# Start-up of the layer-norm and first weight pair: direct block products in place of the seven-product scheme, with new transpose banks and schedule

A Trainium2 kernel in raw Bass for eight cores, reviewed for correctness before it was run.

## The reference

~~~python
import numpy as np
import jax
import jax.numpy as jnp
def _softmax(x, axis=-1):
    return jax.nn.softmax(x, axis=axis)
def _gelu(x):
    return jax.nn.gelu(x, approximate=True)
def _silu(x):
    return jax.nn.silu(x)
def _sigmoid(x):
    return jax.nn.sigmoid(x)
def _layernorm(x, axis=-1, eps=1e-5):
    m = jnp.mean(x, axis=axis, keepdims=True)
    v = jnp.var(x, axis=axis, keepdims=True)
    return (x - m) / jnp.sqrt(v + eps)
def _scatter_add(tgt, idx, src, axis=0):
    return tgt.at[idx].add(src)
def _segment_sum(src, seg, n):
    return jax.ops.segment_sum(src, seg, n)
kernel_name = 'mk_prb_d1_jaxref_2048_968005'
def setup_inputs(seed: int = 0):
    np.random.seed(seed)
    _w = jnp.asarray
    def _L0_attn_setup():
        import jax, jax.numpy as jnp
        import numpy as np
        HIDDEN = 2048
        INTER = 4096
        KCONV = 4096
        DT_RANK = 128
        SSM_N = 16
        B_SZ, SEQ = (2, 4096)
        key = jax.random.key(seed)
        ks = jax.random.split(key, 8)
        s = 0.02
        return {'hidden_states': jax.random.normal(ks[0], (B_SZ, SEQ, HIDDEN), jnp.float32), 'W_in': jax.random.normal(ks[1], (2 * INTER, HIDDEN), jnp.float32) * s, 'conv_w': jax.random.normal(ks[2], (INTER, KCONV), jnp.float32) * s, 'W_x': jax.random.normal(ks[3], (DT_RANK + 2 * SSM_N, INTER), jnp.float32) * s, 'W_dt': jax.random.normal(ks[4], (INTER, DT_RANK), jnp.float32) * s, 'b_dt': jax.random.normal(ks[5], (INTER,), jnp.float32) * s, 'D': jnp.ones((INTER,), jnp.float32), 'W_out': jax.random.normal(ks[6], (HIDDEN, INTER), jnp.float32) * s}
    _L0_attn_in = _L0_attn_setup()
    def _L0_ffn_setup():
        import jax, jax.numpy as jnp
        import numpy as np
        B, P = (32, 256)
        DIMS = [2048, 4096, 4096, 2048]
        key = jax.random.key(seed)
        ks = jax.random.split(key, 7)
        def lin(k, fan_out, fan_in):
            s = 1.0 / np.sqrt(fan_in)
            return jax.random.uniform(k, (fan_out, fan_in), jnp.float32, -s, s)
        return {'classifier_input': jax.random.normal(ks[0], (B, P, DIMS[0]), jnp.float32), 'W1': lin(ks[1], DIMS[1], DIMS[0]), 'b1': jax.random.uniform(ks[2], (DIMS[1],), jnp.float32, -0.02, 0.02), 'W2': lin(ks[3], DIMS[2], DIMS[1]), 'b2': jax.random.uniform(ks[4], (DIMS[2],), jnp.float32, -0.02, 0.02), 'W3': lin(ks[5], DIMS[3], DIMS[2]), 'b3': jax.random.uniform(ks[6], (DIMS[3],), jnp.float32, -0.02, 0.02)}
    _L0_ffn_in = _L0_ffn_setup()
    _d = {
        "L0_attn_hidden_states": _L0_attn_in["hidden_states"],
        "L0_attn_W_in": _L0_attn_in["W_in"],
        "L0_attn_conv_w": _L0_attn_in["conv_w"],
        "L0_attn_W_x": _L0_attn_in["W_x"],
        "L0_attn_W_dt": _L0_attn_in["W_dt"],
        "L0_attn_b_dt": _L0_attn_in["b_dt"],
        "L0_attn_D": _L0_attn_in["D"],
        "L0_attn_W_out": _L0_attn_in["W_out"],
        "L0_ffn_W1": _L0_ffn_in["W1"],
        "L0_ffn_b1": _L0_ffn_in["b1"],
        "L0_ffn_W2": _L0_ffn_in["W2"],
        "L0_ffn_b2": _L0_ffn_in["b2"],
        "L0_ffn_W3": _L0_ffn_in["W3"],
        "L0_ffn_b3": _L0_ffn_in["b3"],
    }
    _x0 = _d["L0_attn_hidden_states"]
    _d["L0_attn_hidden_states"] = jax.random.normal(jax.random.fold_in(jax.random.key(seed), 1), (1, 8192, 2048), dtype=_x0.dtype)
    del _x0
    return _d
def reference(L0_attn_hidden_states, L0_attn_W_in, L0_attn_conv_w, L0_attn_W_x, L0_attn_W_dt, L0_attn_b_dt, L0_attn_D, L0_attn_W_out, L0_ffn_W1, L0_ffn_b1, L0_ffn_W2, L0_ffn_b2, L0_ffn_W3, L0_ffn_b3):
    def _L0_attn_ref(hidden_states, W_in, conv_w, W_x, W_dt, b_dt, D, W_out):
        import jax, jax.numpy as jnp
        import numpy as np
        HIDDEN = 2048
        INTER = 4096
        KCONV = 4096
        DT_RANK = 128
        SSM_N = 16
        B_SZ, SEQ = (2, 4096)
        xz = jnp.einsum('bsh,ih->bsi', hidden_states, W_in)
        x, z = jnp.split(xz, 2, axis=-1)
        x = jnp.einsum('bsk,ik->bsi', x, conv_w)
        x_proj = jnp.einsum('bsi,pi->bsp', x, W_x)
        delta_raw = x_proj[..., :DT_RANK]
        B = x_proj[..., DT_RANK:DT_RANK + SSM_N]
        C = x_proj[..., DT_RANK + SSM_N:]
        delta = jax.nn.softplus(jnp.einsum('bsr,ir->bsi', delta_raw, W_dt))
        y = x * D
        z = jax.nn.silu(z)
        return jnp.einsum('bsi,hi->bsh', y * z, W_out)
    def _L0_ffn_ref(classifier_input, W1, b1, W2, b2, W3, b3):
        import jax, jax.numpy as jnp
        import numpy as np
        B, P = (32, 256)
        DIMS = [2048, 4096, 4096, 2048]
        x = classifier_input
        x = jax.nn.relu(jnp.einsum('bpd,hd->bph', x, W1) + b1)
        x = jax.nn.relu(jnp.einsum('bpd,hd->bph', x, W2) + b2)
        out = jnp.einsum('bpd,od->bpo', x, W3) + b3
        return out
    x = L0_attn_hidden_states
    xn = _layernorm(x, axis=-1)
    x = x + _L0_attn_ref(xn, L0_attn_W_in, L0_attn_conv_w, L0_attn_W_x, L0_attn_W_dt, L0_attn_b_dt, L0_attn_D, L0_attn_W_out) + _L0_ffn_ref(xn, L0_ffn_W1, L0_ffn_b1, L0_ffn_W2, L0_ffn_b2, L0_ffn_W3, L0_ffn_b3)
    return x
~~~

## The kernel before

This version passed the check below.

Parts that the change does not touch are left out, as marked.

~~~python
import numpy as np
import ml_dtypes
from contextlib import ExitStack
import concourse.bass as bass
import concourse.mybir as mybir
from concourse.bass_utils import run_bass_kernel_spmd
F32 = mybir.dt.float32
F16 = mybir.dt.float16
BF16 = mybir.dt.bfloat16
AF = mybir.ActivationFunctionType
ALU = mybir.AluOpType
HID = 2048
INTER = 4096
SEQ = 8192
N_CORES = 8
TC = SEQ // N_CORES
NT = TC // 128
TH = 512
NPAIR = 16
NCH = 4
CW = 256
NRING = 7
BLK = {"11": 0, "22": 1, "12": 2, "21": 3}
FM = [
    dict(w="WX", nk=8, kind="copy", dst="X1S", src=None),
    dict(w="WZ", nk=8, kind="silu", dst="ZS", src=None),
    dict(w="W1", nk=8, kind="relu", bcol=0, dst="H1S", src=None),
    dict(w="WC", nk=16, kind="gate", dst="GS", src="X1S"),
    dict(w="W2", nk=16, kind="relu", bcol=32, dst="H2S", src="H1S"),
]
TM = [
    dict(w="WO", src="GS"),
    dict(w="W3", src="H2S"),
]
class Ctr:
    def __init__(self, name):
        self.name = name
        self.v = 0
        self.h = None
class Line:
    def __init__(self):
        self.ops = []
        self.met = {}
    def need(self, *toks):
        for t in toks:
            if t is None:
                continue
            c, v = t
            if self.met.get(c, 0) < v:
                self.met[c] = v
                self.ops.append(lambda e, c=c, v=v: e.wait_ge(c.h, v))
    def do(self, fn, c=None, n=1):
        if c is None:
            self.ops.append(fn)
            return None
        c.v += n
        self.ops.append(lambda e: fn(e).then_inc(c.h, n))
        return (c, c.v)
def build_program():
    nc = bass.Bass("TRN2", target_bir_lowering=False)
    dram = {}
    def din(name, shape, dt):
        dram[name] = nc.dram_tensor(name, shape, dt, kind="ExternalInput")
    din("X", [TC, HID], F32)
    for st in FM:
        din(st["w"], [128, NPAIR * 4 * st["nk"] * 128], F16)
    for st in TM:
        din(st["w"], [128, NCH * 4 * 16 * CW], F16)
    din("CONST", [128, 97], F32)
    din("IDH", [128, 128], BF16)
    din("BB3", [128, HID], F32)
    dram["OUT"] = nc.dram_tensor("OUT", [TC, HID], F32, kind="ExternalOutput")
    for name in ("X1S", "ZS", "H1S", "GS", "H2S"):
        dram[name] = nc.dram_tensor(name, [128, 4 * 16 * TH], BF16, kind="Internal")
    sp, pool, pe, dve, act = Line(), Line(), Line(), Line(), Line()
    ctrs = []
    def ctr(name):
        c = Ctr(name)
        ctrs.append(c)
        return c
    c_pe, c_act, c_dve, c_pool = ctr("pe"), ctr("act"), ctr("dve"), ctr("pool")
    c_wr = [ctr(f"wr{i}") for i in range(12)]
    c_wo = [ctr(f"wo{i}") for i in range(9)]
    c_xl = [ctr(f"xl{i}") for i in range(NT)]
    c_k = [ctr(f"k{i}") for i in range(2)]
    c_st = [ctr(f"st{i}") for i in range(3)]
    c_zl = [ctr(f"zl{i}") for i in range(3)]
    c_fl = [ctr(f"fl{i}") for i in range(7)]
# ... lines 89 to 94 left out
    with ExitStack() as ctx:
        def sb(name, cols, dt):
            return ctx.enter_context(nc.sbuf_tensor(name, [128, cols], dt))
        sF = sb("sF", 7 * 8192, BF16)
        sW = sb("sW", 9 * 4096, F16)
        sM = sb("sM", 5120, F32)
        sST = sb("sST", NT * 32, F32)
        sCN = sb("sCN", 97, F32)
        sID = sb("sID", 128, BF16)
        ps = [ctx.enter_context(nc.psum_tensor(f"ps{b}", [128, 512], F32)) for b in range(8)]
        for c in ctrs:
            c.h = ctx.enter_context(nc.semaphore(c.name))
# ... lines 107 to 113 left out
        def fbuf(i):
            return sM[:, 1024 + i * 512:1024 + (i + 1) * 512]
        def stg(i, q=None):
            ap = sM[:, 2048 + i * 1024:2048 + (i + 1) * 1024].bitcast(BF16)
            return ap if q is None else ap[:, q * 512:(q + 1) * 512]
        def ring(i):
            return sM[:, 1024 + i * 512:1024 + (i + 1) * 512]
        def b3_at(half):
            c0 = 1024 + NRING * 512 + half * CW
            return sM[:, c0:c0 + CW].unsqueeze(1).broadcast_to([128, 2, CW])
        def by_tiles(ap):
            return ap.rearrange("p (b i) -> p b i", b=2)
        tk_cn = act.do(lambda e: e.dma_start(sCN[:], dram["CONST"][:]), c_k[0], 16)
        tk_id = act.do(lambda e: e.dma_start(sID[:], dram["IDH"][:]), c_k[1], 16)
        def xt(j):
            if j < 6:
                return f_f32(4 + j // 2, j % 2)
            return sW[:, (j - 2) * 4096:(j - 1) * 4096].bitcast(F32)
        def xtm(j):
            return sM[:, (j % 4) * 1024:(j % 4 + 1) * 1024].bitcast(BF16)
        tk_x = {}
        tk_norm = {}
        def load_x(j):
            tk_x[j] = sp.do(lambda e: e.dma_start(xt(j), dram["X"][j * 128:(j + 1) * 128, :]),
                            c_xl[j], 16)
        pairs = [(si, p) for si in range(len(FM)) for p in range(NPAIR)]
        NG = len(pairs)
        gran = [None] * 18
        tk_wr = {}
        raw_at = {}
        def raw_base(g):
            nk = FM[pairs[g][0]]["nk"]
            return (g % 6) * 4096 if nk == 8 else ((g - 48) % 3) * 8192
        holder = [None] * 12
        next_w = [0]
        def load_ready(upto, ahead):
            while next_w[0] < min(NG, upto + 1 + ahead):
                g = next_w[0]
                n4 = 4 * FM[pairs[g][0]]["nk"] * 128
                places = range(raw_base(g) // 2048, (raw_base(g) + n4) // 2048)
                if any(holder[x] is not None and holder[x] > upto for x in places):
                    return
                load_w(g)
                for x in places:
                    holder[x] = g
                next_w[0] += 1
        def load_w(g):
            si, p = pairs[g]
            st = FM[si]
            nk = st["nk"]
            n = nk * 128
            base = raw_base(g)
            raw_at[g] = base
            g0, gn = base // 2048, 4 * n // 2048
            ci = 2 * (base // 4096)
            toks = [None, None]
            for a in ((1, 0) if g == 0 else (0, 1)):
                sp.need(*[gran[x] for x in range(g0 + a * gn // 2, g0 + (a + 1) * gn // 2)])
                c0 = (p * 4 + 2 * a) * n
                toks[a] = sp.do(
                    lambda e, a=a, c0=c0, base=base, n=n, w=st["w"]:
                    e.dma_start(sW[:, base + 2 * a * n:base + (2 * a + 2) * n],
                                dram[w][:, c0:c0 + 2 * n]),
                    c_wr[ci + a], 16)
            tk_wr[g] = toks
        def w_at(g, m):
            n = FM[pairs[g][0]]["nk"] * 128
            if m in (3, 7, 6, 4):
                c0 = raw_at[g] + {3: 0, 7: 1, 6: 2, 4: 3}[m] * n
            else:
                c0 = 24576 + (g % 2) * 6144 + {5: 0, 2: 1, 1: 2}[m] * 2048
            return c0, n
        tk_w = {}
        def w_op(line, c, out, a, b, sub):
            return line.do(lambda e: e.tensor_tensor(out, a, b, ALU.subtract if sub else ALU.add), c)
        def w_sum(g, m):
            c0, n = w_at(g, m)
            raw = [sW[:, raw_at[g] + i * n:raw_at[g] + (i + 1) * n] for i in range(4)]
            out = sW[:, c0:c0 + n]
            a, b, sub = {5: (0, 1, False), 2: (2, 3, False), 1: (0, 3, False),
                         6: (2, 0, True), 7: (1, 3, True)}[m]
            dve.need(tk_wr[g][0] if m == 5 else None, tk_wr[g][1] if m != 5 else None)
            if m in (5, 2, 1):
                dve.need(gran[c0 // 2048])
            else:
                dve.need(tk_w[(g, {6: 2, 7: 5}[m])], tk_w[(g, 1)])
            tk_w[(g, m)] = w_op(dve, c_dve, out, raw[a], raw[b], sub)
        form = {}
        form_tok = {}
        rawblk = {}
        def f_sum(si, m, out, a, b, sub, dt, nchunk, n, toks):
            got = []
            w = n // nchunk
# ... lines 207 to 210 left out
            form[(si, m)] = out
            form_tok[(si, m)] = got
        tk_pe = {}
        def product(key, si, m, bank, g, extra):
            st = FM[si]
            nk = st["nk"]
            c0, _ = w_at(g, m)
            rhs = form[(si, m)]
            ftok = form_tok[(si, m)]
            per = nk // len(ftok)
            if m in (3, 4):
                pe.need(tk_wr[g][0 if m == 3 else 1])
            else:
                pe.need(tk_w[(g, m)])
            pe.need(*extra)
            first = m in (5, 2, 1)
            for k in range(nk):
                if k % per == 0:
                    pe.need(ftok[k // per])
                last = k == nk - 1
                def mm(e, k=k, st0=(first and k == 0), last=last):
                    return e.matmul(ps[bank][:], sW[:, c0 + k * 128:c0 + (k + 1) * 128],
                                    rhs[:, k * TH:(k + 1) * TH], start=st0, stop=last,
                                    skip_group_check=True)
                tk = pe.do(mm, c_pe if last else None)
            tk_pe[key] = tk
        for j in range(NT):
            load_x(j)
        load_ready(-1, 4)
        tk_rstd, tk_evac, bank_tok = {}, {}, {}
        TRB = {(0, 0): 0, (0, 1): 1, (1, 0): 2, (1, 1): 3, (2, 0): 4, (2, 1): 5, (3, 0): 6, (3, 1): 7,
               (4, 1): 0, (5, 1): 1, (7, 1): 2, (4, 0): 3, (6, 1): 4, (5, 0): 5, (6, 0): 6, (7, 0): 7}
        evac_of = {}
        def stats_dve(j):
            sbase = j * 32
            dve.need(tk_x[j])
            for q in range(4):
                t = dve.do(lambda e, q=q: e.bn_stats(sST[:, sbase + q * 6:sbase + q * 6 + 6],
                                                     xt(j)[:, q * 512:(q + 1) * 512]), c_dve)
            dve.need(t)
            return dve.do(lambda e: e.bn_aggr(sST[:, sbase + 24:sbase + 26],
                                              sST[:, sbase:sbase + 24]), c_dve)
        def rstd_act(j, tok):
            sbase = j * 32
            act.need(tok, tk_cn)
            t = act.do(lambda e: e.activation(sST[:, sbase + 26:sbase + 27], sST[:, sbase + 25:sbase + 26],
                                              AF.Ln, bias=sCN[:, 96:97], scale=1.0), c_act)
            act.need(t)
            tk_rstd[j] = act.do(lambda e: e.activation(sST[:, sbase + 27:sbase + 28],
                                                       sST[:, sbase + 26:sbase + 27],
                                                       AF.Exp, bias=0.0, scale=-0.5), c_act)
        def norm(j, line, c):
            sbase = j * 32
            line.need(tk_rstd[j], tk_x[j])
            if j >= 4:
                line.need(tk_tr[j - 4])
            tk_norm[j] = line.do(lambda e: e.tensor_scalar(
                xtm(j), xt(j), sST[:, sbase + 24:sbase + 25], sST[:, sbase + 27:sbase + 28],
                ALU.subtract, ALU.mult), c)
        def norm_halves(j):
            sbase = j * 32
            for q in (1, 0):
                dve.need(tk_rstd[j], tk_x[j], tk_tr[j - 4])
                tk_norm[j] = dve.do(lambda e, q=q: e.tensor_scalar(
                    xtm(j)[:, q * 1024:(q + 1) * 1024], xt(j)[:, q * 1024:(q + 1) * 1024],
                    sST[:, sbase + 24:sbase + 25], sST[:, sbase + 27:sbase + 28],
                    ALU.subtract, ALU.mult), c_dve)
                tk_half[(j, q)] = tk_norm[j]
        def negmean_dve(j):
            sbase = j * 32
            dve.need(tok_a[j])
            tk_neg[j] = dve.do(lambda e: e.tensor_scalar(
                sST[:, sbase + 29:sbase + 30], sST[:, sbase + 24:sbase + 25], -1.0, None, ALU.mult), c_dve)
        def nmr_act(j):
            sbase = j * 32
            act.need(tk_rstd[j], tk_neg[j])
            tk_nmr[j] = act.do(lambda e: e.activation(
                sST[:, sbase + 28:sbase + 29], sST[:, sbase + 29:sbase + 30], AF.Copy, bias=0.0,
                scale=sST[:, sbase + 27:sbase + 28]), c_act)
        def norm_act(j):
            sbase = j * 32
            act.need(tk_nmr[j], tk_x[j])
            if j >= 4:
                act.need(tk_tr[j - 4])
            tk_norm[j] = act.do(lambda e: e.activation(
                xtm(j), xt(j), AF.Identity, bias=sST[:, sbase + 28:sbase + 29],
                scale=sST[:, sbase + 27:sbase + 28]), c_act)
        tok_a = {}
        tk_nmr = {}
        tk_neg = {}
        tk_half = {}
        tk_tr = {}
        tr_tok = {}
        def transposes(j, qs=None):
            pe.need(tk_id)
            for q in qs or ((0, 1) if j < 4 else (1, 0)):
                pe.need(tk_half.get((j, q), tk_norm[j]))
                b = TRB[(j, q)]
                pe.need(bank_tok.get(b))
                view = ps[b][:].bitcast(BF16)
                for kk in range(8):
                    k = q * 8 + kk
                    tok = pe.do(lambda e, k=k, kk=kk, view=view: e.transpose(
                        view[:, kk * 128:(kk + 1) * 128],
                        xtm(j)[:, k * 128:(k + 1) * 128], sID[:]), c_pe if kk == 7 else None)
                tr_tok[(j, q)] = (b, tok)
            tk_tr[j] = tok
        XN = {"22": (0, 0), "11": (0, 4096), "12": (2, 0), "21": (2, 4096)}
        def evac_tr(j, q, line):
            b, tok = tr_tok[(j, q)]
            blk = f"{q + 1}{j // 4 + 1}"
            s, lo = XN[blk]
            dst = f_at(s, F16, lo, 4096).rearrange("p (k t) -> p k t", k=8)[:, :, (j % 4) * 128:(j % 4 + 1) * 128]
            src = ps[b][:].bitcast(BF16).rearrange("p (k t) -> p k t", k=8)
            if line is dve:
                dve.need(tok)
                t = dve.do(lambda e: e.tensor_copy(dst, src), c_dve)
            else:
                act.need(tok)
                t = act.do(lambda e: e.activation(dst, src, AF.Copy, bias=0.0, scale=1.0), c_act)
            bank_tok[b] = evac_of[(j, q)] = t
            tk_evac.setdefault(blk, []).append(t)
        xn = {b: f_at(s, F16, lo, 4096) for b, (s, lo) in XN.items()}
        OUT1, OUT3, OUT4 = f_at(3, F16, 0, 4096), f_at(1, F16, 0, 4096), f_at(1, F16, 4096, 4096)
        def by_tile(ap, t):
            return ap.rearrange("p (k t) -> p k t", k=8)[:, :, t * 128:(t + 1) * 128]
        def tile_form(m, t):
            out, a, b, sub = {1: (OUT1, "11", "22", False), 3: (OUT3, "12", "22", True)}[m]
            dve.need(evac_of[(t, 0)] if m == 1 else evac_of[(t + 4, 0)], evac_of[(t + 4, 1)])
            tok = w_op(dve, c_dve, by_tile(out, t), by_tile(xn[a], t), by_tile(xn[b], t), sub)
            form[(0, m)], form_tok[(0, m)] = out, [tok]
        def S(j):
            tok_a[j] = stats_dve(j)
        def N(j):
            norm(j, dve, c_dve)
        def N_act(j):
            nmr_act(j)
            norm_act(j)
        def R(j):
            rstd_act(j, tok_a[j])
        def E(j, q, line=act):
            evac_tr(j, q, line)
        S(0)
        R(0)
        S(1)
        R(1)
        N(0)
        transposes(0)
        S(2)
        negmean_dve(2)
        N(1)
        transposes(1)
        E(0, 0)
        E(0, 1)
        R(2)
        N_act(2)
        transposes(2)
        S(3)
        E(1, 0)
        R(3)
        norm(3, pool, c_pool)
        E(1, 1)
        E(2, 0)
        S(4)
        negmean_dve(4)
        R(4)
        N_act(4)
        transposes(4)
        S(5)
        negmean_dve(5)
        R(5)
        N_act(5)
        S(6)
        negmean_dve(6)
        R(6)
        N_act(6)
        E(2, 1, dve)
        transposes(3)
        transposes(5)
        S(7)
        E(3, 0, dve)
        R(7)
        E(4, 1)
        E(5, 1)
        norm_halves(7)
        w_sum(0, 2)
        transposes(6)
        E(6, 1)
        transposes(7, (1,))
        E(7, 1)
        gran[8] = gran[9] = tk_norm[6]
        gran[10] = gran[11] = tk_norm[7]
        load_ready(-1, 5)
        w_sum(0, 5)
        w_sum(1, 2)
        w_sum(1, 5)
        for t in range(4):
            tile_form(1, t)
        w_sum(0, 1)
        E(3, 1)
        E(4, 0)
        E(5, 0)
        for si in range(3):
            form[(si, 2)], form_tok[(si, 2)] = xn["11"], [evac_of[(3, 0)]]
            form[(si, 5)], form_tok[(si, 5)] = xn["22"], [tk_evac["22"][-1]]
        product((0, 2), 0, 2, 1, 0, [bank_tok[1], *tk_evac["11"]])
        transposes(7, (0,))
        E(6, 0, dve)
        E(7, 0, dve)
        product((0, 5), 0, 5, 0, 0, [bank_tok[0]])
        product((1, 2), 0, 2, 4, 1, [bank_tok[4]])
        product((1, 5), 0, 5, 3, 1, [bank_tok[3]])
        pe.need(*[bank_tok[x] for x in (2, 5, 6, 7)])
        for t in range(4):
            tile_form(3, t)
        def early_forms():
            f_sum(0, 4, OUT4, xn["21"], xn["11"], True, F16, 2, 4096, [*tk_evac["21"], *tk_evac["11"]])
        def late_forms():
            f_sum(0, 6, xn["12"], xn["12"], xn["11"], False, F16, 2, 4096,
                  [form_tok[(0, 3)][-1], tk_evac["12"][-1]])
            f_sum(0, 7, xn["21"], xn["21"], xn["22"], False, F16, 2, 4096, [form_tok[(0, 4)][-1]])
            for si in (1, 2):
                for m in (1, 3, 4, 6, 7):
                    form[(si, m)], form_tok[(si, m)] = form[(0, m)], form_tok[(0, m)]
        tk_xc = {}
        def x_copy(j):
            rows = slice(j * 128, (j + 1) * 128)
            tk_xc[j] = act.do(lambda e: e.dma_start(dram["OUT"][rows, :], dram["X"][rows, :]), c_bx[j % 2], 16)
        tk_s2, tk_d, tk_e, tk_c22, tk_c11 = {}, {}, {}, {}, {}
        tk_o = {}
        tk_store = {}
        tk_z = {}
        stored = {}
        bank_a, bank_b, bank_c = {}, {}, {}
        def banks(g):
            s = g % 2
            return 3 * s, 3 * s + 1, 3 * s + 2
        def snap_b(g):
            _, b, _ = banks(g)
            act.need(tk_pe[(g, 2)], tk_c11.get(g - 2), tk_o.get((g - 2, "11")), tk_c22.get(g - 2))
            tk_s2[g] = act.do(lambda e: e.activation(e_buf(g % 2), ps[b][:], AF.Copy, bias=0.0, scale=1.0), c_act)
        def make_d(g):
            a, _, _ = banks(g)
            dve.need(tk_s2[g], tk_pe[(g, 5)])
            tk_d[g] = dve.do(lambda e: e.tensor_tensor(e_buf(g % 2), ps[a][:], e_buf(g % 2), ALU.add), c_dve)
        def make_e(g):
            _, _, c = banks(g)
            dve.need(tk_d[g], tk_pe[(g, 1)])
            tk_e[g] = dve.do(lambda e: e.tensor_tensor(e_buf(g % 2), ps[c][:], e_buf(g % 2), ALU.subtract), c_dve)
        def bias_of(st, p, half):
            col = st["bcol"] + half * 16 + p
# ... lines 462 to 464 left out
        def free_stage(line, g):
            line.need(tk_store.get(g - 3))
        def emit_final(g, blk, src, tok):
            si, p = pairs[g]
            st = FM[si]
            half = int(blk[0]) - 1
            dst = stg(g % 3, BLK[blk])
            kind = st["kind"]
            if kind == "gate":
                dve.need(tok, tk_z[g])
                tk_o[(g, blk)] = dve.do(lambda e: e.scalar_tensor_tensor(
                    dst, src, d_of(p, half), dst, ALU.mult, ALU.mult), c_dve)
                return
            act.need(tok)
            free_stage(act, g)
            if kind == "copy":
                fn = lambda e: e.activation(dst, src, AF.Copy, bias=0.0, scale=1.0)
            elif kind == "silu":
                fn = lambda e: e.activation(dst, src, AF.Silu, bias=0.0, scale=1.0)
            else:
                fn = lambda e: e.activation(dst, src, AF.Relu, bias=bias_of(st, p, half), scale=1.0)
            tk_o[(g, blk)] = act.do(fn, c_act)
        def close(g, m):
            a, b, _ = banks(g)
            si, p = pairs[g]
            direct = FM[si]["kind"] == "copy"
            blk = "22" if m == 6 else "11"
            bank = a if m == 6 else b
            dve.need(tk_pe[(g, m)], tk_e[g])
            if direct:
                free_stage(dve, g)
                out = stg(g % 3, BLK[blk])
            elif m == 6:
                dve.need(tk_o.get((g - 2, "22")))
                out = fbuf(g % 2)
            else:
                out = e_buf(g % 2)
            t = dve.do(lambda e: e.tensor_tensor(out, ps[bank][:], e_buf(g % 2), ALU.add), c_dve)
            (tk_c22 if m == 6 else tk_c11)[g] = t
            if direct:
                tk_o[(g, blk)] = t
            else:
                emit_final(g, blk, out, t)
        def store_pair(g):
            si, p = pairs[g]
            d = dram[FM[si]["dst"]][:, :].rearrange("p (b k t) -> p b k t", b=4, k=16)[:, :, p, :]
            pool.need(*[tk_o[(g, b)] for b in BLK])
            tk_store[g] = pool.do(
                lambda e: e.dma_start(d, stg(g % 3).rearrange("p (b t) -> p b t", b=4)), c_st[g % 3], 16)
            stored[FM[si]["dst"]] = [tk_store[x] for x in range(max(0, g - 2), g + 1)]
        def load_z(g):
            si, p = pairs[g]
            s = dram["ZS"][:, :].rearrange("p (b k t) -> p b k t", b=4, k=16)[:, :, p, :]
            pool.need(tk_store.get(g - 3), *stored["ZS"])
            tk_z[g] = pool.do(
                lambda e: e.dma_start(stg(g % 3).rearrange("p (b t) -> p b t", b=4), s), c_zl[g % 3], 16)
        SLOT = {3: {5: 4, 2: 5, 1: 0, 6: 6, 7: 3, 3: 1, 4: 2}}
        def follow(cur):
            return {5: cur[5], 2: cur[2], 1: cur[1], 6: cur[3], 7: cur[4], 3: cur[6], 4: cur[7]}
        for s in (4, 5, 6):
            SLOT[s] = follow(SLOT[s - 1])
        SRC = {3: "X1S", 4: "H1S", 5: "GS", 6: "H2S"}
        LAND = {"22": 5, "11": 2, "12": 6, "21": 7}
        tk_raw = {}
        def load_blk(s, blk, toks, q=pool):
            slot = SLOT[s][LAND[blk]]
            c = c_fl[slot] if q is pool else c_hl[BLK[blk]]
            q.need(*toks)
            q.need(*stored[SRC[s]])
            o = BLK[blk] * 8192
            tk_raw[(s, blk)] = q.do(lambda e: e.dma_start(f_at(slot), dram[SRC[s]][:, o:o + 8192]),
                                       c, 16)
        def new_forms(s, m, toks=()):
            def at(x):
                return f_at(SLOT[s][LAND[x]])
            if m in (5, 2):
                blk = {5: "22", 2: "11"}[m]
                form[(s, m)], form_tok[(s, m)] = at(blk), [tk_raw[(s, blk)]]
                return
            a, b, sub = {1: ("11", "22", False), 3: ("12", "22", True), 4: ("21", "11", True),
                         6: ("12", "11", False), 7: ("21", "22", False)}[m]
            need = [tk_raw[(s, a)], tk_raw[(s, b)], *toks]
            if m == 6:
                need.append(form_tok[(s, 3)][-1])
            if m == 7:
                need.append(form_tok[(s, 4)][-1])
            f_sum(s, m, f_at(SLOT[s][m]), at(a), at(b), sub, BF16, 4, 8192, need)
        def phase_a(g, between=None):
            si, _ = pairs[g]
            a, b, c = banks(g)
            if g > 1:
                product((g, 5), si, 5, a, g, [tk_c22.get(g - 2)])
                product((g, 2), si, 2, b, g, [tk_c11.get(g - 2), tk_s2.get(g - 2)])
            if between is not None:
                phase_c(between)
            product((g, 1), si, 1, c, g, [tk_e.get(g - 2)])
            n = FM[si]["nk"] * 128
            for m in (5, 2, 1):
                gran[w_at(g, m)[0] // 2048] = tk_pe[(g, m)]
        def phase_b(g):
            si, _ = pairs[g]
            a, b, _ = banks(g)
            product((g, 3), si, 3, a, g, [tk_d[g]])
            product((g, 4), si, 4, b, g, [tk_s2[g]])
        def phase_c(g):
            si, _ = pairs[g]
            a, b, _ = banks(g)
            product((g, 6), si, 6, a, g, [tk_o[(g, "12")]])
            product((g, 7), si, 7, b, g, [tk_o[(g, "21")]])
            n4 = 4 * FM[si]["nk"] * 128
            for x in range(raw_at[g] // 2048, (raw_at[g] + n4) // 2048):
                gran[x] = tk_pe[(g, 7)]
        def is_last(g):
            return g + 1 == NG or pairs[g + 1][0] != pairs[g][0]
        out_first = {}
        for g in range(NG):
            si, p = pairs[g]
            st = FM[si]
            kind = st["kind"]
            s_next = si + 1
            first = p == 0 and si >= 3
            if first:
                phase_a(g, between=g - 1)
                snap_b(g)
                if si == 3:
                    new_forms(si, 3, [tk_pe[(g - 1, 4)]])
                w_sum(g + 1, 5)
                w_sum(g + 1, 2)
                make_d(g)
                close(g - 1, 6)
                if si != 3:
                    new_forms(si, 3, [tk_pe[(g - 1, 6)]])
                close(g - 1, 7)
                new_forms(si, 4, [tk_pe[(g - 1, 7)]])
                make_e(g)
                w_sum(g + 1, 1)
                w_sum(g, 6)
                w_sum(g, 7)
                new_forms(si, 6)
            else:
                phase_a(g)
                if g > 0:
                    phase_c(g - 1)
                snap_b(g)
                if 0 < g < NG - 1:
                    w_sum(g + 1, 5)
                    w_sum(g + 1, 2)
                make_d(g)
                if g == 0:
                    early_forms()
                if g + 1 < NG:
                    w_sum(g + 1, 1)
                make_e(g)
                w_sum(g, 6)
                w_sum(g, 7)
                if g == 0:
                    late_forms()
                if g > 0:
                    close(g - 1, 6)
                    close(g - 1, 7)
            phase_b(g)
            a, b, _ = banks(g)
            emit_final(g, "12", ps[a][:], tk_pe[(g, 3)])
            emit_final(g, "21", ps[b][:], tk_pe[(g, 4)])
            if first:
                new_forms(si, 7)
            load_ready(g - 1, 6)
            last = is_last(g)
            tail = last and si >= 2
            if tail and si >= 3:
                load_blk(s_next, "22", [tk_pe[(g, 5)]])
                load_blk(s_next, "11", [tk_pe[(g, 2)]])
            if tail and si == 2:
                load_blk(s_next, "21", [tk_pe[(g, 1)]])
            if g > 0:
                store_pair(g - 1)
            if tail and si >= 3:
                load_blk(s_next, "12", [tk_pe[(g, 3)]])
                load_blk(s_next, "21", [tk_pe[(g, 4)]])
            if si == 2 and p == 8:
                bg = [tk_norm[j] for j in range(6)]
                load_blk(3, "22", bg)
                load_blk(3, "11", bg)
                load_blk(3, "12", bg)
            if g % 4 == 3 and g < 4 * NT:
                x_copy(g // 4)
            if g + 1 < NG and FM[pairs[g + 1][0]]["kind"] == "gate":
                load_z(g + 1)
            if tail:
                new_forms(s_next, 5)
                new_forms(s_next, 2)
                if g + 1 < NG:
                    new_forms(s_next, 1, [tk_pe[(g, 1)]] if si >= 3 else [tk_pe[(g, 5)], tk_pe[(g, 2)]])
        L = NG - 1
        def slot_toks(i):
            return [gran[2 * i], gran[2 * i + 1]]
        base_of = {g: raw_at[g] // 4096 for g in (L - 2, L - 1, L)}
        order = [base_of[L - 2], base_of[L - 2] + 1, base_of[L - 1], base_of[L - 1] + 1, 6, 7, 8]
        late = [base_of[L], base_of[L] + 1]
        wslot = {}
        wtok = {}
        wfree = {}
        def o_at(i):
            return sW[:, i * 4096:(i + 1) * 4096]
        def o_load(si, c, key, slot):
            a, b = int(key[0]) - 1, int(key[1]) - 1
            c0 = ((c * 2 + a) * 2 + b) * 4096
            sp.need(*wfree[slot])
            wslot[(si, c, key)] = slot
            wtok[(si, c, key)] = sp.do(
                lambda e: e.dma_start(o_at(slot), dram[TM[si]["w"]][:, c0:c0 + 4096]), c_wo[slot], 16)
        def o_sum(si, c, m, slot=None):
            x, y, sub = {5: ("11", "12", False), 2: ("21", "22", False), 1: ("11", "22", False),
                         6: ("21", "11", True), 7: ("12", "22", True)}[m]
            ax, ay = o_at(wslot[(si, c, x)]), o_at(wslot[(si, c, y)])
            toks = [wtok[(si, c, x)], wtok[(si, c, y)]]
            if slot is None:
                slot = wslot[(si, c, x)]
                toks += [wtok[(si, c, {6: 2, 7: 5}[m])][-1], wtok[(si, c, 1)][-1]]
# ... lines 684 to 695 left out
        OB = {"A": [6, 7], "B": [a_k, b_k], "C": [c_k, c_l]}
        ob_tok = {6: [], 7: [], a_k: [tk_c22[L - 1]], b_k: [tk_c11[L - 1]], c_k: [tk_e[L - 1]], c_l: [tk_e[L]]}
        e_start = []
        def o_product(si, c, m, extra):
            s = 5 + si
            bs = OB[{5: "A", 3: "A", 6: "A", 2: "B", 4: "B", 7: "B", 1: "C"}[m]]
            key = {3: "11", 4: "22"}.get(m, m)
            w = o_at(wslot[(si, c, key)])
            wt = wtok[(si, c, key)]
            wts = wt if isinstance(wt, list) else [wt]
            lhs = form[(s, m)]
            ftok = form_tok[(s, m)]
            per = 16 // len(ftok)
            wper = 16 // len(wts)
            for u in range(2):
                pe.need(*extra(u))
                for tp in (2 * u, 2 * u + 1):
                    lo = (tp % 2) * CW
                    for k in range(16):
                        if tp == 0 and k % per == 0:
                            pe.need(ftok[k // per])
                        if tp == 0 and k % wper == 0:
                            pe.need(wts[k // wper])
                        last = k == 15
                        start = m in (5, 2, 1) and k == 0 and tp % 2 == 0
                        def mm(e, tp=tp, k=k, start=start, last=last, bank=bs[u], lo=lo):
                            return e.matmul(ps[bank][:, lo:lo + CW],
                                            lhs[:, k * TH + tp * 128:k * TH + (tp + 1) * 128],
                                            w[:, k * CW:(k + 1) * CW], start=start, stop=last,
                                            skip_group_check=True)
                        t = pe.do(mm, c_pe if last and tp % 2 == 1 else None)
                tk_pe[("o", si, c, m, u)] = t
            wfree[wslot[(si, c, key)]] = [t]
        ot = {}
        items = [(si, c, m, u) for si in range(2) for c in range(NCH) for m in (3, 4, 6, 7) for u in range(2)]
        tk_ro, tk_rst = {}, {}
        def place(name, si, c, m, u):
            ih, th = {3: (0, 1), 4: (1, 0), 6: (1, 1), 7: (0, 0)}[m]
            r0 = th * 512 + u * 256
            c0 = ih * 1024 + c * CW
            return dram[name][r0:r0 + 256, c0:c0 + CW].rearrange("(b p) i -> p b i", b=2)
        def is_end(n):
            return len(items) - 2 <= n < len(items)
        tk_res = {}
        def res_load(n):
            si, c, m, u = items[n]
            sp.need(tk_rst[n - 32], tk_rst[n - NRING])
            src = place("OUT", si, c, m, u)
            tk_res[n] = sp.do(lambda e: e.dma_start(by_tiles(ring(n % NRING)), src), c_res[u], 16)
        def r_store(n):
# ... lines 746 to 816 left out
        for i in range(9):
            wfree[i] = [t for t in slot_toks(i) if t is not None]
        def o_prepare(si, c, slots, then=lambda key: None):
            for key, s in zip(("11", "12", "21", "22"), slots[:4]):
                o_load(si, c, key, s)
# ... lines 822 to 949 left out
def kernel(**inputs):
    X = np.asarray(inputs["L0_attn_hidden_states"], np.float32).reshape(SEQ, HID)
# ... lines 952 to 954 left out
    D = np.asarray(inputs["L0_attn_D"], np.float32)
# ... lines 956 to 984 left out
~~~

## The change

The first weight pair of stage `WX` is taken out of the seven-product scheme and computed as eight plain block products, two per output block. Its first two blocks need only the first four token tiles, so TensorE can start real matmuls while tiles 4 to 7 are still being normalised and transposed. The four results go to the third staging buffer, which lies outside the normalised-tile buffers, and are stored to `X1S` by `std_store`. The main loop then starts at pair `NS`, and the transposes of tiles 4 to 7 cycle through banks 4 to 7 so that banks 0 and 1 stay free for the direct products.

~~~diff
--- before.py
+++ after.py
@@ -19,8 +19,9 @@
 NPAIR = 16
 NCH = 4
 CW = 256
 NRING = 7
+NS = 1
 BLK = {"11": 0, "22": 1, "12": 2, "21": 3}
 FM = [
     dict(w="WX", nk=8, kind="copy", dst="X1S", src=None),
     dict(w="WZ", nk=8, kind="silu", dst="ZS", src=None),
@@ -166,9 +167,9 @@
             raw_at[g] = base
             g0, gn = base // 2048, 4 * n // 2048
             ci = 2 * (base // 4096)
             toks = [None, None]
-            for a in ((1, 0) if g == 0 else (0, 1)):
+            for a in (0, 1):
                 sp.need(*[gran[x] for x in range(g0 + a * gn // 2, g0 + (a + 1) * gn // 2)])
                 c0 = (p * 4 + 2 * a) * n
                 toks[a] = sp.do(
                     lambda e, a=a, c0=c0, base=base, n=n, w=st["w"]:
@@ -235,12 +236,14 @@
                 tk = pe.do(mm, c_pe if last else None)
             tk_pe[key] = tk
         for j in range(NT):
             load_x(j)
+            if j in (3, 5) and next_w[0] < NS:
+                load_ready(-1, 1 + next_w[0])
         load_ready(-1, 4)
         tk_rstd, tk_evac, bank_tok = {}, {}, {}
         TRB = {(0, 0): 0, (0, 1): 1, (1, 0): 2, (1, 1): 3, (2, 0): 4, (2, 1): 5, (3, 0): 6, (3, 1): 7,
-               (4, 1): 0, (5, 1): 1, (7, 1): 2, (4, 0): 3, (6, 1): 4, (5, 0): 5, (6, 0): 6, (7, 0): 7}
+               (4, 1): 4, (4, 0): 5, (5, 1): 6, (5, 0): 7, (6, 1): 4, (6, 0): 5, (7, 1): 6, (7, 0): 7}
         evac_of = {}
         def stats_dve(j):
             sbase = j * 32
             dve.need(tk_x[j])
@@ -268,10 +271,10 @@
                 xtm(j), xt(j), sST[:, sbase + 24:sbase + 25], sST[:, sbase + 27:sbase + 28],
                 ALU.subtract, ALU.mult), c)
         def norm_halves(j):
             sbase = j * 32
-            for q in (1, 0):
-                dve.need(tk_rstd[j], tk_x[j], tk_tr[j - 4])
+            for q in ((0, 1) if j < 4 else (1, 0)):
+                dve.need(tk_rstd[j], tk_x[j], tk_tr.get(j - 4))
                 tk_norm[j] = dve.do(lambda e, q=q: e.tensor_scalar(
                     xtm(j)[:, q * 1024:(q + 1) * 1024], xt(j)[:, q * 1024:(q + 1) * 1024],
                     sST[:, sbase + 24:sbase + 25], sST[:, sbase + 27:sbase + 28],
                     ALU.subtract, ALU.mult), c_dve)
@@ -349,87 +352,113 @@
         def R(j):
             rstd_act(j, tok_a[j])
         def E(j, q, line=act):
             evac_tr(j, q, line)
+        tk_std, tk_open = {}, {}
+        def std(g, blk, order=(0, 1)):
+            i, j = int(blk[0]) - 1, int(blk[1]) - 1
+            bank = 2 * g + i
+            pe.need(bank_tok.get(bank))
+            pe.need(tk_wr[g][i])
+            for b in order:
+                pe.need(*[evac_of[(4 * j + t, b)] for t in range(4)])
+                rhs = xn[f"{b + 1}{j + 1}"]
+                for k in range(8):
+                    st0, last = b == order[0] and k == 0, b == order[1] and k == 7
+                    def mm(e, k=k, st0=st0, last=last, rhs=rhs, c0=raw_at[g] + (2 * i + b) * 1024 + k * 128):
+                        return e.matmul(ps[bank][:], sW[:, c0:c0 + 128], rhs[:, k * TH:(k + 1) * TH],
+                                        start=st0, stop=last, skip_group_check=True)
+                    tk = pe.do(mm, c_pe if last else None)
+            tk_std[(g, blk)] = tk
+        def std_out(g, blk, place):
+            bank = 2 * g + int(blk[0]) - 1
+            s, q = place
+            act.need(tk_std[(g, blk)])
+            bank_tok[bank] = tk_open[(g, blk)] = act.do(
+                lambda e: e.activation(stg(s, q), ps[bank][:], AF.Copy, bias=0.0, scale=1.0), c_act)
         S(0)
         R(0)
         S(1)
+        negmean_dve(1)
+        N(0)
         R(1)
-        N(0)
+        N_act(1)
         transposes(0)
         S(2)
         negmean_dve(2)
-        N(1)
         transposes(1)
-        E(0, 0)
-        E(0, 1)
         R(2)
         N_act(2)
         transposes(2)
         S(3)
-        E(1, 0)
         R(3)
-        norm(3, pool, c_pool)
+        E(0, 0, dve)
+        E(0, 1, dve)
+        E(1, 0, dve)
         E(1, 1)
         E(2, 0)
+        E(2, 1)
+        norm_halves(3)
+        transposes(3)
+        E(3, 0, dve)
+        E(3, 1, dve)
+        std(0, "11")
         S(4)
         negmean_dve(4)
         R(4)
         N_act(4)
-        transposes(4)
         S(5)
         negmean_dve(5)
         R(5)
+        std_out(0, "11", (2, 0))
         N_act(5)
+        transposes(4)
+        std(0, "21")
+        transposes(5)
         S(6)
         negmean_dve(6)
+        E(4, 1)
         R(6)
+        std_out(0, "21", (2, 3))
+        E(4, 0, dve)
         N_act(6)
-        E(2, 1, dve)
-        transposes(3)
-        transposes(5)
+        transposes(6)
         S(7)
-        E(3, 0, dve)
+        E(5, 1)
         R(7)
-        E(4, 1)
-        E(5, 1)
+        E(5, 0, dve)
         norm_halves(7)
-        w_sum(0, 2)
-        transposes(6)
+        transposes(7)
         E(6, 1)
-        transposes(7, (1,))
-        E(7, 1)
+        E(6, 0)
+        E(7, 1, dve)
+        E(7, 0, dve)
+        std(0, "12", (1, 0))
+        std_out(0, "12", (2, 2))
+        std(0, "22", (1, 0))
+        std_out(0, "22", (2, 1))
         gran[8] = gran[9] = tk_norm[6]
         gran[10] = gran[11] = tk_norm[7]
-        load_ready(-1, 5)
-        w_sum(0, 5)
-        w_sum(1, 2)
-        w_sum(1, 5)
-        for t in range(4):
-            tile_form(1, t)
-        w_sum(0, 1)
-        E(3, 1)
-        E(4, 0)
-        E(5, 0)
+        for g in range(NS):
+            gran[2 * g] = gran[2 * g + 1] = tk_std[(g, "22")]
+        load_ready(-1, 6)
         for si in range(3):
             form[(si, 2)], form_tok[(si, 2)] = xn["11"], [evac_of[(3, 0)]]
             form[(si, 5)], form_tok[(si, 5)] = xn["22"], [tk_evac["22"][-1]]
-        product((0, 2), 0, 2, 1, 0, [bank_tok[1], *tk_evac["11"]])
-        transposes(7, (0,))
-        E(6, 0, dve)
-        E(7, 0, dve)
-        product((0, 5), 0, 5, 0, 0, [bank_tok[0]])
-        product((1, 2), 0, 2, 4, 1, [bank_tok[4]])
-        product((1, 5), 0, 5, 3, 1, [bank_tok[3]])
-        pe.need(*[bank_tok[x] for x in (2, 5, 6, 7)])
+        for t in range(4):
+            tile_form(1, t)
+        w_sum(NS, 5)
+        w_sum(NS, 2)
+        w_sum(NS, 1)
         for t in range(4):
             tile_form(3, t)
         def early_forms():
             f_sum(0, 4, OUT4, xn["21"], xn["11"], True, F16, 2, 4096, [*tk_evac["21"], *tk_evac["11"]])
         def late_forms():
+            done = [tk_std[(g, "22")] for g in range(NS)]
             f_sum(0, 6, xn["12"], xn["12"], xn["11"], False, F16, 2, 4096,
-                  [form_tok[(0, 3)][-1], tk_evac["12"][-1]])
-            f_sum(0, 7, xn["21"], xn["21"], xn["22"], False, F16, 2, 4096, [form_tok[(0, 4)][-1]])
+                  [form_tok[(0, 3)][-1], *tk_evac["12"], *done])
+            f_sum(0, 7, xn["21"], xn["21"], xn["22"], False, F16, 2, 4096, [form_tok[(0, 4)][-1], *done])
             for si in (1, 2):
                 for m in (1, 3, 4, 6, 7):
                     form[(si, m)], form_tok[(si, m)] = form[(0, m)], form_tok[(0, m)]
         tk_xc = {}
@@ -510,15 +539,20 @@
             d = dram[FM[si]["dst"]][:, :].rearrange("p (b k t) -> p b k t", b=4, k=16)[:, :, p, :]
             pool.need(*[tk_o[(g, b)] for b in BLK])
             tk_store[g] = pool.do(
                 lambda e: e.dma_start(d, stg(g % 3).rearrange("p (b t) -> p b t", b=4)), c_st[g % 3], 16)
-            stored[FM[si]["dst"]] = [tk_store[x] for x in range(max(0, g - 2), g + 1)]
+            stored[FM[si]["dst"]] = [tk_store[x] for x in range(g - 2, g + 1) if x in tk_store]
         def load_z(g):
             si, p = pairs[g]
             s = dram["ZS"][:, :].rearrange("p (b k t) -> p b k t", b=4, k=16)[:, :, p, :]
             pool.need(tk_store.get(g - 3), *stored["ZS"])
             tk_z[g] = pool.do(
                 lambda e: e.dma_start(stg(g % 3).rearrange("p (b t) -> p b t", b=4), s), c_zl[g % 3], 16)
+        def std_store():
+            d = dram["X1S"][:, :].rearrange("p (b k t) -> p b k t", b=4, k=16)[:, :, 0, :]
+            pool.need(*[tk_open[(0, b)] for b in BLK])
+            tk_store[-1] = pool.do(
+                lambda e: e.dma_start(d, stg(2).rearrange("p (b t) -> p b t", b=4)), c_st[2], 16)
         SLOT = {3: {5: 4, 2: 5, 1: 0, 6: 6, 7: 3, 3: 1, 4: 2}}
         def follow(cur):
             return {5: cur[5], 2: cur[2], 1: cur[1], 6: cur[3], 7: cur[4], 3: cur[6], 4: cur[7]}
         for s in (4, 5, 6):
@@ -551,14 +585,13 @@
             f_sum(s, m, f_at(SLOT[s][m]), at(a), at(b), sub, BF16, 4, 8192, need)
         def phase_a(g, between=None):
             si, _ = pairs[g]
             a, b, c = banks(g)
-            if g > 1:
-                product((g, 5), si, 5, a, g, [tk_c22.get(g - 2)])
-                product((g, 2), si, 2, b, g, [tk_c11.get(g - 2), tk_s2.get(g - 2)])
+            product((g, 5), si, 5, a, g, [tk_c22.get(g - 2), bank_tok.get(a)])
+            product((g, 2), si, 2, b, g, [tk_c11.get(g - 2), tk_s2.get(g - 2), bank_tok.get(b)])
             if between is not None:
                 phase_c(between)
-            product((g, 1), si, 1, c, g, [tk_e.get(g - 2)])
+            product((g, 1), si, 1, c, g, [tk_e.get(g - 2), bank_tok.get(c)])
             n = FM[si]["nk"] * 128
             for m in (5, 2, 1):
                 gran[w_at(g, m)[0] // 2048] = tk_pe[(g, m)]
         def phase_b(g):
@@ -576,9 +609,11 @@
                 gran[x] = tk_pe[(g, 7)]
         def is_last(g):
             return g + 1 == NG or pairs[g + 1][0] != pairs[g][0]
         out_first = {}
-        for g in range(NG):
+        std_store()
+        early_forms()
+        for g in range(NS, NG):
             si, p = pairs[g]
             st = FM[si]
             kind = st["kind"]
             s_next = si + 1
@@ -602,25 +637,23 @@
                 w_sum(g, 7)
                 new_forms(si, 6)
             else:
                 phase_a(g)
-                if g > 0:
+                if g > NS:
                     phase_c(g - 1)
                 snap_b(g)
-                if 0 < g < NG - 1:
+                if g < NG - 1:
                     w_sum(g + 1, 5)
                     w_sum(g + 1, 2)
                 make_d(g)
-                if g == 0:
-                    early_forms()
                 if g + 1 < NG:
                     w_sum(g + 1, 1)
                 make_e(g)
                 w_sum(g, 6)
                 w_sum(g, 7)
-                if g == 0:
+                if g == NS:
                     late_forms()
-                if g > 0:
+                if g > NS:
                     close(g - 1, 6)
                     close(g - 1, 7)
             phase_b(g)
             a, b, _ = banks(g)
@@ -635,9 +668,9 @@
                 load_blk(s_next, "22", [tk_pe[(g, 5)]])
                 load_blk(s_next, "11", [tk_pe[(g, 2)]])
             if tail and si == 2:
                 load_blk(s_next, "21", [tk_pe[(g, 1)]])
-            if g > 0:
+            if g > NS:
                 store_pair(g - 1)
             if tail and si >= 3:
                 load_blk(s_next, "12", [tk_pe[(g, 3)]])
                 load_blk(s_next, "21", [tk_pe[(g, 4)]])
~~~

## The check

The check is the build for the chip, then a run in the instruction-level simulator with its race detector on. The run must end, and the outputs must be finite and agree with the reference within bounds. The ways it can end:

A. it passes
B. a data race: two accesses to the same memory (SBUF, PSUM or DRAM) that nothing orders, a PSUM bank conflict among them
C. a semaphore race: a wait that different increments can meet, or an increment or clear that is not ordered with a wait and can change what the wait sees
D. deadlock or hang: instructions wait on each other for ever, whether the build finds the cycle, the simulator stops, or the run times out
E. NaN or inf turns up in an output or on the way
F. wrong values: finite, but they differ from the reference by more than the check allows
G. a read of memory that was never written or still holds another tile's data, or an access out of bounds
H. the build refuses the kernel: no space, an operand or instruction that the hardware rules do not allow, or a check of the builder such as low-precision accumulation
I. the chip stops the program with an error

## The review, before the run

**Block algebra.** `w_sum` and the forms fix the raw order as A11, A12, A21, A22. For example, product 6 is `(2, 0, True)` against 12+11, and product 7 is `(1, 3, True)` against 21+22. `std` reads `raw_at[g] + (2 * i + b) * 1024` against `xn[f"{b + 1}{j + 1}"]`, which is A(i,b)·B(b,j). One block is 8·128 = 1024 columns. Load half `i` holds raws 2i and 2i+1, so `tk_wr[g][i]` is the right wait. `start` is set once and `stop` once per block. Correct.

**PSUM banks, in build order.**
- Banks 0 and 1: transposes of tile 0, read by `E(0,0)` and `E(0,1)`. Then `std` 11 and 21, each waiting on `bank_tok`. Then `std` 12 and 22, waiting on the `tk_open` that `std_out` put there.
- Banks 4 and 5: tile 2, then tile 4 (after `E(2,0)`, `E(2,1)`), then tile 6 (after `E(4,1)`, `E(4,0)`). Every `E` is issued before the next transpose, so the token fetched is current.
- Banks 6 and 7: tiles 3, 5 and 7, in the same way.
- Pair 1 uses banks 3, 4, 5 and pair 2 uses 0, 1, 2. `phase_a` now adds `bank_tok.get(a)`, `(b)` and `(c)`.
- The old `pe.need` on banks 2, 5, 6, 7 is gone. Bank 2 and bank 5 are covered by `phase_a`. Banks 6 and 7 are covered because `std(0,"12")` waits for every evacuation of tiles 4 to 7.

**In-place forms.** `late_forms` overwrites `xn["12"]` and `xn["21"]`, which `std` reads. Both sums now wait on `tk_std[(0,"22")]`, the last direct product on PE, as well as on forms 3 and 4. `early_forms` has already made DVE wait for all of blocks 21 and 11.

**Shortened waits.** Form 2 carries only `evac_of[(3,0)]`, and the old product's extra wait on all of `tk_evac["11"]` is gone. PE has already waited for each of those tokens in `std(0,"11")`.

**Staging.** `stg(2)` is `sM` columns 4096 to 5120. `xtm` ends at 4096, so there is no overlap. Quarters 0, 3, 2, 1 match `BLK`. `tk_store[-1]` is exactly what `free_stage` looks up for pair 2. Pair 3 looks up key 0 and finds nothing, which is right because `stg(0)` had no earlier store. `c_st[2]` goes to 16 for `std_store` and 32 for pair 2. Pool issues the second store only after ACT and DVE passed the wait for 16. The final `stored["X1S"]` covers pairs 13, 14, 15, and pair 14's cumulative count includes `std_store`.

**Weight slots.** Pair 0 is loaded once, after `load_x(3)`. Pairs 1 to 3 follow. Pairs 4 and 5 wait on `tk_norm[6]` and `tk_norm[7]`, whose inputs sit in those slots. Pair 6 reuses slot 0 and waits on `gran[0]` and `gran[1]`, set to `tk_std[(0,"22")]`. Its `c_wr[0]` and `c_wr[1]` rise from 16 to 32 only after PE consumed 16. `w_sum(1, ·)` runs 5, 2, 1, so the half-0 wait precedes sum 1.

**Normalised tiles.** Tile 3 moves from Pool to `norm_halves`; `tk_tr.get(-1)` is None and skipped. Tile 1 moves to ACT after `negmean_dve(1)`. Tiles 4 to 7 wait on `tk_tr[j-4]`. Writes over `xtm` by `e_buf` and `stg` follow PE tokens later than every transpose.

**Deadlock.** ACT places `std_out` 11 before `N_act(5)`. `std` 11 needs only tiles 0 to 3 and weight 0. ACT's `R(6)` and `R(7)` need `S(6)` and `S(7)`. `S(6)` has no blocked predecessor on DVE. `S(7)` follows `E(4,0,dve)`, which needs only tile 4. `phase_c(0)`, `close(0)` and `store_pair(0)` are all skipped by `g > NS`. No cycle found.

**Numerics.** The direct product uses F16 operands and fp32 accumulation and rounds to bf16 as before, so it is no worse than the scheme it replaces.

The least trust goes to the bookkeeping of the missing pair 0: key -1, the `.get` lookups and the hand-set `gran`. Each entry was followed and holds.

A 88%, B 4%, C 2%, D 2%, E 0.5%, F 2%, G 0.5%, H 0.7%, I 0.3%

Forecast: A.

## The result

The version passed the check. It also gave the right result on a Trainium2 chip.

## Why

The check passed and the chip gave the right result. No earlier failing try and no run with a part left out is shown, so the reasons below come from reading the code. None of the altered versions described below was run.

**Transpose banks.** Tiles 2, 4 and 6 share banks 4 and 5. Tiles 3, 5 and 7 share banks 6 and 7. The guard is `pe.need(bank_tok.get(b))`, which fetches whatever token is stored when that line is traced. So each evacuation must stand in the code before the next transpose into its bank. It does: `E(2, 1)` precedes `transposes(4)`, `E(4, 0, dve)` precedes `transposes(6)`, and `E(5, 0, dve)` precedes `transposes(7)`. Had `transposes(6)` stood before the evacuations of tile 4, it would have fetched the tokens of tile 2, already met. TensorE could then have overwritten tile 4 unread.

**Direct products.** Banks 0 and 1 each hold two groups in turn. The second names the first one's evacuation as a condition, because `std_out` stores its token in `bank_tok[bank]`; in this order `need` finds it met, since `transposes(6)` has already waited for `tk_norm[6]`, which ScalarE makes after `std_out` 11 and 21. The group opens with `b == order[0] and k == 0`. Blocks "12" and "22" run in order (1, 0), so a fixed `b == 0` would have set `start` in the middle. The first eight matmuls would then have added to old contents, and the late `start` would have overwritten their sum, giving wrong values.

**Pairs 1 and 2.** Pair 1 uses banks 3, 4 and 5, and pair 2 uses 0, 1 and 2. `std` has already made TensorE wait for every evacuation of all eight tiles, which covers banks 2 to 7. For banks 0 and 1, `product((g, 4), si, 4, b, g, [tk_s2[g]])` of pair 1 waits for `snap_b(1)`, which follows all four `std_out` calls on ScalarE. The added `bank_tok.get(...)` terms state these conditions openly; in this order `need` finds them met.

**In-place forms.** `late_forms` overwrites `xn["12"]` and `xn["21"]`, which `std` reads. It runs after `make_d(1)` and `make_e(1)`, whose VectorE waits name products that follow `std(0, "22")` on TensorE. That already orders the overwrite, provided the sums run on VectorE (the body of `f_sum` is partly left out). The `done` list guards against a move of `late_forms` to an earlier place.

**Weight slot 0.** Normally `phase_c` sets `gran`, but pair 0 has no `phase_c` now. The lines `gran[2 * g] = gran[2 * g + 1] = tk_std[(g, "22")]` replace it. `load_ready(0, 6)` in the first trip loads pair 6 into the same columns. Without those lines its wait would be on None, and the load could overwrite weights that `std` was still reading.

**Staging and stores.** `std_store` uses `stg(2)`, columns 4096 to 5120 of `sM`, beyond the last `xtm`. Key -1 is what `free_stage` looks up for pair 2. With key 0 instead, pair 2 would have found nothing and could have written `stg(2)` during the store. The final wait on pair 14's store asks for 96 on `c_st[2]`: five stores of pairs 2, 5, 8, 11 and 14, plus `std_store`.

**First-trip conditions.** `if g == NS: late_forms()` and the earlier `early_forms()` keep every form defined. With `g == 0` left in place, the loop would never have built form 4, and `form[(si, m)]` would have raised a KeyError in `phase_b(1)`.

The evidence does not settle the numerical margin, nor whether the start-up became faster.

## On a chip

A simulator pass alone would leave open how the real PSUM treats two engines in one bank and which written-bits an earlier kernel left; the Trainium skill's "PSUM — Partial Sum Buffer" says a collision raises an error and that the bits persist across kernels. Here the code orders each bank by tokens and opens each direct group with `start`, and the chip run gave the right result, though how many runs that covers is not shown.

## The review in hindsight

The forecast was right. What decided it was following the bookkeeping of the missing pair 0 (key -1, the `.get` lookups, the hand-set `gran`) together with the check that "every `E` is issued before the next transpose, so the token fetched is current".

Two guards were given more weight than they carry. "Both sums now wait on `tk_std[(0,"22")]`" is true as a condition, but `make_d(1)` and `make_e(1)` have already made VectorE wait for later TensorE products, so `need` adds no new wait. Likewise "Bank 2 and bank 5 are covered by `phase_a`" names a restated condition; `std` had already waited for those evacuations. Neither changes the conclusion. The remark that the direct product is "no worse" numerically was argued from dtypes and not measured.

## What to carry to other kernels

When the first trip of a pipelined loop is taken out and done another way, list everything that trip left behind for later trips: buffer-free tokens, bank tokens, store tokens, and work hung on `g == 0`. Each must be set by hand or shown to be unneeded, because a `.get` that returns None drops a wait without any message. Where a token table is read at trace time, check that the line that sets each entry stands before the line that reads it.
